# A change to a kernel

A Trainium2 kernel in Tile. Each change is traced through the code before it is run; then its result is given, and at the end why.

## The inputs

The reference program's inputs, by name, type and shape:

~~~text
x: float32 [4, 1024, 256]
ctx_768: float32 [4, 77, 192]
L0_attn_w_attn: float32 [768, 256]
L0_attn_w_proj: float32 [256, 256]
L0_xattn_Wq: float32 [256, 1024]
L0_xattn_Wk: float32 [192, 1024]
L0_xattn_Wv: float32 [192, 1024]
L0_xattn_Wo: float32 [1024, 256]
L0_xattn_bo: float32 [256]
L0_ffn_w_gate: float32 [1024, 256]
L0_ffn_w_up: float32 [1024, 256]
L0_ffn_w_down: float32 [256, 1024]
L1_attn_W: float32 [784, 256]
L1_xattn_Wq: float32 [256, 512]
L1_xattn_Wk: float32 [192, 512]
L1_xattn_Wv: float32 [192, 512]
L1_xattn_Wo: float32 [512, 256]
L1_xattn_bo: float32 [256]
L1_ffn_w_gate: float32 [704, 256]
L1_ffn_w_up: float32 [704, 256]
L1_ffn_w_down: float32 [256, 704]
~~~

## The kernel

This version passes the check below. Parts that the changes do not touch are left out, as marked.

~~~python
import math
from collections import deque
from contextlib import ExitStack
import numpy as np
import ml_dtypes
import concourse.bass as bass
import concourse.tile as tile
from concourse import mybir
from concourse._compat import with_exitstack
F32 = mybir.dt.float32
F32R = mybir.dt.float32r
BF = mybir.dt.bfloat16
# ... lines 13 to 15 left out
AX = mybir.AxisListType
PSUM = bass.MemoryType.PSUM
DRAM = bass.MemoryType.DRAM
B, T, C = 4, 1024, 256
NT = T // 128
# ... lines 21 to 27 stand in the diff
    c["ident"] = np.eye(128, dtype=np.float32)
# ... lines 29 to 36 stand in the diff
    t = np.arange(T) % 128
    for r in range(63):
        dl[0, 15 + r] = t == r + 1
        dl[1, 15 + r] = t == r + 65
    dl[0, 78] = t >= 64
    c["dl0"] = dl.astype(bf)
    dr = np.zeros((96, 4, 2, 128))
    ind = np.zeros((96, 4, 32))
    for p in range(3):
        for h in range(4):
            dr[3 + p * 4 + h, h] = -1.0
            ind[3 + p * 4 + h, h] = 1.0
    for r in range(63):
        dr[15 + r] = np.where(np.arange(128) % 64 < r + 1, NEG, 0.0)
    dr[78] = NEG
    c["dr0"] = dr.reshape(96, 1024).astype(bf)
# ... lines 53 to 91 stand in the diff
    def __init__(self, ctx, tc, ins, out, consts, nb=B):
        self.tc, self.nc = tc, tc.nc
        nc = self.nc
        self.i, self.c, self.out = ins, consts, out
        self.nb = nb
        self.cp = ctx.enter_context(tc.tile_pool(name="cp", bufs=1))
        self.sb = ctx.enter_context(tc.tile_pool(name="sb", bufs=1))
        self.ps = ctx.enter_context(tc.tile_pool(name="ps", bufs=1, space=PSUM))
        self.dr = ctx.enter_context(tc.tile_pool(name="dr", bufs=1, space=DRAM))
        self.n = 0
        self.const(("ident", F32))
        for nm, w, v in (("mhalf", NT, -0.5), ("ones", 128, 1.0), ("eps1", 1, 1e-7), ("magic", 1, self.MAGIC)):
            t = self.cp.tile([128, w], F32, name=nm)
            nc.gpsimd.memset(t, v)
            setattr(self, nm, t)
        self.X = {}
        self.absn = 0
        self.phase, self.turn = 0, {}
# ... lines 110 to 119 stand in the diff
        {"xn": "ot", "xX": "QS", "E": "V", "xph": "y0", "xpl": "y1", "wst": "P", "kh": "KS", "q4s": "VsJ", "ps": 0},
        {"xn": "DL0", "xX": "QS", "E": "V", "xph": "WAh", "xpl": "WAl", "wst": "P", "kh": "yTh", "q4s": "VsJ", "ps": 1},
        {"xn": "DL1", "xX": "KS", "E": "V", "xph": "qp", "xpl": "qp", "wst": "P", "kh": "yTl", "q4s": "VsJ", "ps": 1},
    )
    @staticmethod
    def lane(alt):
        return ("TB", "WB") if (alt or {}).get("ps") else ("T", "W")
    def t(self, shape, dt, tag, alt=None):
        self.n += 1
        tag = (alt or {}).get(tag, tag)
# ... lines 130 to 141 stand in the diff
            self.X[b, g] = self.t([128, 4, C], F32, "X")
            self.nc.sync.dma_start(self.X[b, g], v[g])
    def store_x(self, b, dst, g, t0=0, n=4):
        v = dst.rearrange("(g t p) c -> g p t c", g=2, p=128)
        self.nc.sync.dma_start(v[g][:, t0 : t0 + n], self.X[b, g][:, t0 : t0 + n])
    def xt(self, b, i):
        return self.X[b, i // 4][:, i % 4, :]
    def split_sb(self, h, l, src, eng=None):
# ... lines 150 to 152 left out
    evac_hl = split_sb
    def mm3(self, out, a, b, first=True, last=True):
        nc = self.nc
        seq = []
        for (ah, al), (bh, bl) in zip(a, b):
            seq += [(ah, bh), (ah, bl), (al, bh)]
        for n, (x, y) in enumerate(seq):
            nc.tensor.matmul(out, x, y, start=first and n == 0, stop=last and n == len(seq) - 1)
# ... lines 161 to 163 left out
        st = self.t([128, 4, 6], F32, "_lnst")[:, :n]
# ... lines 165 to 180 left out
    def ln(self, b, g, src=None, t0=0, n=4, alt=None):
        nc = self.nc
        xn = self.t([128, n if alt else 4, C], F32, "xn", alt)[:, :n]
        if src is None:
            x = self.X[b, g][:, t0 : t0 + n]
        else:
            x = xn
            nc.sync.dma_start(x, src.rearrange("(g t p) c -> g p t c", g=2, p=128)[g])
        rs, mb = self.stats(x)
        for i in range(n):
            nc.gpsimd.tensor_scalar(xn[:, i, :], x[:, i, :], mb[:, i : i + 1], rs[:, i : i + 1], ALU.add, ALU.mult)
# ... lines 192 to 202 stand in the diff
        h = self.t([128, 2, n], F32R, "WAh")
        l = self.t([128, 2, n], F32R, "WAl")
        for c in range(2):
            st = self.t([128, 1024], F32, "wst")
            nc.sync.dma_start(st[:, :n], src[c * 128 : (c + 1) * 128, :])
            if scale_cols:
                nc.vector.tensor_scalar(st[:, :scale_cols], st[:, :scale_cols], 0.25, None, ALU.mult)
# ... lines 210 to 220 left out
    def qkv(self, src, wd, nw, gl=None, w=None):
        nc = self.nc
        wh, wl = w or self.load_w(wd, nw)
        V, vv = [], []
# ... lines 225 to 231 stand in the diff
            vv.append(V[half][:, :, 0 : H * 17].rearrange("p t (h e) -> p t h e", e=17))
            nc.gpsimd.memset(V[half][:, :, H * 17 :], 0.0)
            nc.gpsimd.memset(vv[half][:, :, :, 16:17], 1.0)
            h = self.t([128, 2, 512], F32R, "yTh")
            l = self.t([128, 2, 512], F32R, "yTl")
            self.xT(xn, h, l, "Q")
# ... lines 238 to 364 stand in the diff
        r = self.t([128, 4, 4], F32, "_orec")
        nc.vector.reciprocal(r, pv[:, :, :, 16])
        nc.vector.tensor_tensor(
            y[ch][:, :, g * 64 : (g + 1) * 64].rearrange("p q (h e) -> p q h e", h=4),
            pv[:, :, :, 0:16],
            r.unsqueeze(3).to_broadcast([128, 4, 4, 16]),
            ALU.mult,
        )
    def proj_res(self, b, y):
        nc = self.nc
        w = self.t([128, 2, 2, 256], F32R, "WAh")
# ... lines 376 to 389 stand in the diff
            xs = self.X[b, jj // 2][:, (jj % 2) * 2 : (jj % 2) * 2 + 2, :].rearrange("p t c -> p (t c)")
            nc.vector.tensor_tensor(xs, xs, po, ALU.add)
# ... lines 392 to 408 stand in the diff
        for g in range(4):
# ... lines 410 to 417 stand in the diff
            f, a = pend.popleft()
            f(*a)
        self.load_x(b, self.i["x"][b])
        yield from self.proj_res(b, y)
    def prep_ctx(self):
        nc = self.nc
        self.MD, self.UD = [], []
        for u in range(3):
            self.MD.append(self.dr.tile([2, 128, 2, 4, 616], F32, name=f"MD{u}"))
            self.UD.append(self.dr.tile([2, 4, 616, 256], F32, name=f"UD{u}"))
# ... lines 428 to 434 left out
        st = self.t([128, 1024], F32, "wst")[:96, : 2 * 308].rearrange("p (c n) -> p c n", c=2)
# ... lines 436 to 439 left out
    def prep_x(self, u):
        nc = self.nc
        L, half = self.XU[u]
        if u != 1:
            self.load_ctx()
        k2 = 0
        for nm in ("Wk", "Wv"):
            for hg in range(2):
# ... lines 448 to 455 left out
                for q in range(2):
                    Wst = self.t([128, 2, 256], F32R, "xph" if k2 % 2 == 0 else "xpl")
                    k2 += 1
                    s2 = self.t([128, 1024], F32, "wst")[:, :512].rearrange("p (c n) -> p c n", c=2)
                    src = self.i[L + ("_Wq" if nm == "Wk" else "_Wo")]
# ... lines 461 to 470 left out
                    for e in range(2):
                        hh = hg * 4 + q * 2 + e
# ... lines 473 to 476 left out
                        if nm == "Wk":
                            for c in range(2):
                                pm = self.p("T")
# ... lines 480 to 482 left out
                        else:
                            us = self.t([77, 2, 4, 256], F32R, "R1")
                            for bb in range(2):
                                pm = self.p("T")
# ... lines 487 to 500 left out
    def XA(self, b, L, gs=(0, 1), alt=None):
        nc = self.nc
        T_, W_ = self.lane(alt)
# ... lines 504 to 506 left out
        for k, g in enumerate(gs):
            xn = self.ln(b, g, alt=alt)
# ... lines 509 to 512 left out
        for u in (0, 1) if L == 0 else (2,):
            if alt:
                M = [self.t([128, 2, 616], F32R, f"M{c}", alt) for c in range(2)]
                U = [self.t([128, 5, 256], F32R, f"U{t}", alt) for t in range(2)]
            else:
                M = self.t([128, 2, 2, 616], F32R, "R0")
                M = [M[:, c] for c in range(2)]
                U = self.t([128, 2, 5, 256], F32R, "R1")
                U = [U[:, t] for t in range(2)]
            for c in range(2):
                nc.sync.dma_start(M[c].bitcast(F32), self.MD[u][c, :, :, b, :])
            for t in range(2):
                nc.sync.dma_start(U[t][:, :4].bitcast(F32), self.UD[u][t, b, :512].rearrange("(c p) n -> p c n", p=128))
                nc.sync.dma_start(U[t][:104, 4].bitcast(F32), self.UD[u][t, b, 512:])
            def head(i):
                k = i - 4 * gs[0]
                tk = slice(k * 128, (k + 1) * 128)
# ... lines 530 to 537 stand in the diff
                    nc.vector.tensor_reduce(mx[:, g * 4 : g * 4 + 4], Sv, AX.X, ALU.max, negate=True)
                    for k in range(4):
                        n = g * 4 + k
                        nc.scalar.activation(E[:, n * 77 : (n + 1) * 77], Sv[:, k, :], AF.Exp, bias=mx[:, n : n + 1], accum_out=sm[:, n : n + 1])
                nc.vector.reciprocal(sm, sm)
                E8 = E[:, :616].rearrange("p (h k) -> p h k", k=77)
                nc.gpsimd.tensor_tensor(E8, E8, sm.unsqueeze(2).to_broadcast([128, 8, 77]), ALU.mult)
                return E
# ... lines 546 to 556 stand in the diff
                self.mm3(po[:, :256], [(ph[c], pl[c]) for c in cs], [(U[0][cs[c][0], c, :], U[1][cs[c][0], c, :]) for c in range(5)])
                nc.vector.tensor_tensor(self.xt(b, i), self.xt(b, i), po[:, :256], ALU.add)
            prev = None
            for i in range(4 * gs[0], 4 * gs[-1] + 4):
# ... lines 561 to 568 left out
    def prep_f0(self):
# ... lines 570 to 573 left out
        for n, nm in enumerate(("w_gate", "w_up", "w_down")):
            src = self.i["L0_ffn_" + nm]
# ... lines 576 to 601 left out
    def F0(self, b):
# ... lines 603 to 607 left out
        for g in range(2):
            xn = self.ln(b, g)
# ... lines 610 to 631 left out
            def up(i):
                hp = h2[:, i % 2]
                for n in range(4):
                    S = self.p("T")
# ... lines 636 to 657 left out
            def down(i, a, hq):
# ... lines 659 to 663 left out
                po = self.p("W")
# ... lines 665 to 683 left out
    def a1_gates(self, gl):
# ... lines 685 to 690 left out
        nc.scalar.activation(ab, ab, AF.Exp, scale=-1.0)
        nc.scalar.activation(ab, ab, AF.Ln, bias=1.0)
        nc.vector.scalar_tensor_tensor(l2, g2, 0.0, ab, ALU.min, ALU.subtract)
        ps = self.p("D")
# ... lines 695 to 708 left out
        W = self.dr.tile([4, 3, 32, 128], BF, tag="locd", name=f"locd_{self.n}", bufs=2)
        for g in range(4):
            nc.sync.dma_start(W[g].rearrange("p r n -> r p n"), lp[g * 32 : (g + 1) * 32])
        DL = [self.t([96, T], BF, f"DL{s}") for s in range(2)]
        for s in range(2):
            nc.sync.dma_start(DL[s], self.c["dl0"][s])
        DU = self.t([128, 4, 256], F32, "y0").rearrange("p a b -> p (a b)")
        DR = DU[:96, 0:512].bitcast(BF)
# ... lines 717 to 729 left out
    def a1_main(self, b, V, dr, gt, cs):
        nc = self.nc
        ew, W, DL, DR, ub = gt
        Ds, O, st = {}, {}, {}
        chunks = [(g, c) for g in range(4) for c in cs]
        def load_gates(g, c, new):
            if new:
                for s in range(2):
                    nc.sync.dma_start(DL[s][3:15], W[g].rearrange("p (h j) n -> (p h) (j n)", h=4))
            nc.sync.dma_start(DR[0:3].rearrange("k h j t -> k h (j t)"), W[g].rearrange("p (h j) n -> p h (j n)", h=4)[:, :, c * 256 : c * 256 + 256])
        def local(g, k):
            S = self.p("D")
            nc.tensor.matmul(S, self.ind, DL[0][:, k * 512 : (k + 1) * 512], start=True, stop=True)
# ... lines 743 to 755 stand in the diff
            q0 = max(j, 2 * c) * 128
            w = (2 * c + 2) * 128 - q0
            P = self.t([128, 4, 256], F32, "P")
            i0 = max(j + 1, 2 * c)
            ni = 2 * c + 2 - i0
            Vs = None
            if ni:
                Vs = self.t([128, 2, 83], F32, "VsJ")
                nc.gpsimd.memset(Vs[:, :ni, 68:83], 0.0)
                o = self.eo(j) + i0 - j - 1
                nc.gpsimd.tensor_tensor(
                    Vs[:, :ni, 0:68].rearrange("p i (h e) -> p i h e", h=4),
                    V[j // 4][:, j % 4, g * 68 : g * 68 + 68].rearrange("p (h e) -> p h e", h=4).unsqueeze(1).to_broadcast([128, ni, 4, 17]),
# ... lines 769 to 785 stand in the diff
                Pd = P[:, :, 256 - w : 384 - w]
                nc.gpsimd.tensor_tensor(Pd, Pd, Ds[g, c][:, j - 2 * c], ALU.mult)
            return P, Vs, i0
        def pv(g, c, j, P, Vs, i0):
            if j == 2 * c:
                O[g, c] = self.p("O")
            Oc = O[g, c]
            fin = (c > 0 and j == 2 * c - 1) or (c == 0 and j == 1)
            for i in range(max(j, 2 * c), 2 * c + 2):
                c0 = (i - 2 * c) * 128
                for hh in range(4):
                    h = g * 4 + hh
                    r = slice(hh * 32, hh * 32 + 32)
                    if i == j:
                        lhs, o0 = V[j // 4][:, j % 4, h * 17 : h * 17 + 32], 256 + c0
                    else:
                        lhs, o0 = Vs[:, i - i0, hh * 17 : hh * 17 + 32], c0
                    nc.tensor.matmul(Oc[r, o0 : o0 + 128], lhs, P[:, hh, c0 : c0 + 128], start=j == 2 * c and i == 2 * c, stop=fin and i == 2 * c + 1)
            if fin:
                out(g, c)
        def out(g, c):
            Oc = O[g, c]
            a = 128 if c == 0 else 0
            ot = self.t([128, 512], F32, "ot")[:, :256]
# ... lines 810 to 814 left out
            for j in range(2):
                nc.tensor.transpose(ps[:, j * 128 : (j + 1) * 128], ot[:, j * 128 : (j + 1) * 128], self.ident)
            pv_ = ps.rearrange("p (q h e) -> p q h e", q=2, h=4)
            r = self.t([128, 2, 4], F32, "_orec")
            nc.vector.reciprocal(r, pv_[:, :, :, 16])
            y = self.t([128, 2, 4, 16], F32, "yy")
            nc.vector.tensor_tensor(y, pv_[:, :, :, 0:16], r.unsqueeze(3).to_broadcast([128, 2, 4, 16]), ALU.mult)
            xv = self.X[b, c // 2][:, (c % 2) * 2 : (c % 2) * 2 + 2, g * 64 : (g + 1) * 64]
# ... lines 823 to 829 stand in the diff
            units = [2 * c, 2 * c + 1] + list(range(2 * c))
            nxt = chunks[n + 1] if n + 1 < len(chunks) else None
# ... lines 832 to 838 stand in the diff
                pend.append((g, c, j) + scores(g, c, j))
                if len(pend) > self.LAG1:
                    pv(*pend.popleft())
                if need and (pend[0][0], pend[0][1] // 2) == need:
# ... lines 843 to 853 left out
    def A1_front(self, b):
        gl = self.t([128, NT, H], F32, "g_lt")
        V, dr = yield from self.qkv(self.xs[b] if b in self.xs else self.i["x"][b], self.wa1, 784, gl)
        self.ready[1, b] = V, dr, gl
    def A1(self, b, after=(), cs=(0, 1, 2, 3)):
        if (1, b) in self.ready:
            V, dr, gl = self.ready.pop((1, b))
# ... lines 861 to 865 left out
    def fp4(self, x, nb, guard, alt=None):
# ... lines 867 to 882 left out
    KD = ((0, 128), (128, 128), (256, 128), (384, 128), (512, 96), (608, 96))
    def prep_f1(self):
# ... lines 885 to 887 left out
        for n, nm in enumerate(("w_gate", "w_up")):
            src = self.i["L1_ffn_" + nm].rearrange("(t p) k -> p t k", p=88)
# ... lines 890 to 919 left out
    def F1(self, b, groups=((0, 4), (4, 4)), alt=None, keep=None):
        nc = self.nc
        T_, W_ = self.lane(alt)
# ... lines 923 to 931 left out
        for t0, nt in groups:
            g = t0 // 4
            xn = self.ln(b, g, t0=t0 % 4, n=nt, alt=alt)
# ... lines 935 to 939 left out
            self.xT(xn, h, l, T_)
            yield
            def up(i):
                tk = slice(i * 128, (i + 1) * 128)
                hp = self.t([128, 704], F32, "E", alt)
# ... lines 945 to 952 stand in the diff
                            nc.vector.scalar_tensor_tensor(th, th, 1.0, S, ALU.add, ALU.mult)
                        else:
                            nc.scalar.activation(uu, S, AF.Copy)
                        yield
                    nc.gpsimd.tensor_tensor(hp[:, q * 352 : (q + 1) * 352], th, uu, ALU.mult)
                self.fp4(hp[:, 0:704], 44, 2e-12, alt)
                yield
                return (hp,)
# ... lines 961 to 971 stand in the diff
                cs = [(slice(0, n), slice(c * 128, (c + 1) * 128)) for c, (_, n) in enumerate(self.KD)]
                self.mm3(po[:, :256], [(hh[c], hl2[c]) for c in cs], [(d1[0][cs[c][0], c, :], d1[1][cs[c][0], c, :]) for c in range(6)])
                xr = self.X[b, g][:, t0 % 4 + i, :]
                nc.vector.scalar_tensor_tensor(xr, po[:, :256], 0.5, xr, ALU.mult, ALU.add)
# ... lines 976 to 997 left out
def run_all(g):
    for _ in g:
        pass
# ... lines 1001 to 1003 left out
def take(g, n):
    for _ in range(n):
        if next(g, g) is g:
            return
        yield
def weave(a, na, b, nb):
    live = {0: (a, na), 1: (b, nb)}
    done = [0, 0]
    while live:
        k = min(live, key=lambda k: done[k] / live[k][1])
        try:
            next(live[k][0])
            done[k] += 1
        except StopIteration:
            del live[k]
        yield
def spill(K, b):
    K.n += 1
    K.xs[b] = K.dr.tile([T, C], F32, name=f"xs{b}")
    for g in range(2):
        K.store_x(b, K.xs[b], g)
    yield
def schedule(K, nb):
    K.prep_a0()
    preps = chain(K.prep_x(0), K.prep_p0(), K.prep_x(1), K.prep_f0())
# ... lines 1029 to 1035 stand in the diff
        if b == 0:
# ... lines 1037 to 1043 stand in the diff
        if b + 1 < nb:
            run_all(weave(K.A1(b, K.A1_front(b + 1)), 108, side, 85 if b == 0 else 68))
        else:
            run_all(weave(K.A1(b, (), (0, 1)), 26, K.XA(b - 1, 1), 20))
            run_all(weave(K.A1(b, (), (2, 3)), 60, zip2(K.F1(b - 1), K.XA(b, 1, (0,), K.XL)), 62))
    b = nb - 1
# ... lines 1050 to 1052 left out
def parts(K, phases, nb):
    ph = phases[0]
    if ph == "A0":
        K.prep_a0()
        run_all(K.prep_p0())
    elif ph in ("X0", "X1"):
        K.prep_ctx()
        for u in (0, 1) if ph == "X0" else (2,):
            run_all(K.prep_x(u))
# ... lines 1062 to 1068 stand in the diff
        run_all(K.prep_f1())
    if ph == "F0":
        K.const(("identb", BF))
    if ph == "A0":
        run_all(K.A0_front(0))
# ... lines 1074 to 1091 left out
def decoder_kernel(ctx, tc, ins, consts, out, phases=None, nb=B):
    K = Kern(ctx, tc, ins, out, consts, nb=nb)
# ... lines 1094 to 1099 left out
def prepare(inputs):
    arrays = {}
    for name in _INS:
# ... lines 1103 to 1106 left out
        if name == "ctx_768":
            a = a.reshape(B * 77, 192).T
        if name in _TRANS:
            a = a.T
        arrays[name] = np.ascontiguousarray(a)
    return arrays
# ... lines 1113 to 1119 stand in the diff
    feed = {f"in_{k}": v for k, v in arrays.items()}
    feed.update({f"c_{k}": v for k, v in consts.items()})
    return feed
def kernel(**inputs):
    import concourse.bacc as _bacc
    from concourse.bass_utils import run_bass_kernel_spmd as _run
# ... lines 1126 to 1129 left out
~~~

## The check

Each version is built for the chip and then run in the instruction-level simulator with its race detector on. The run must end, and the outputs must be finite and agree with the reference within bounds. A version can fail by a data race, a semaphore race, a deadlock, NaN or inf, wrong values, a read of memory that it has not written, or a refusal by the build. The simulator fills memory that was never written with NaN and refuses most reads of bytes that still belong to an earlier tile. Tile gives a tile its slot at its first write; tiles of one tag take their slots in the order in which the code first writes them, while other ready work may be reordered; a deadlock over slots is found when the kernel is built.

## Change 1, to the kernel above

~~~diff
--- before.py
+++ after.py
@@ -21,7 +21,9 @@
 H = 16
 D = 16
 NEG = -30000.0
-ABS_ACT = (1, 5)
+def round12(x):
+    m, e = np.frexp(np.asarray(x, np.float64))
+    return np.ldexp(np.round(m * 4096.0), e - 12)
 def const_arrays():
     bf = ml_dtypes.bfloat16
     c = {}
@@ -29,8 +31,11 @@
     c["identb"] = np.eye(128).astype(bf)
     q = np.arange(128)[:, None]
     k = np.arange(128)[None, :]
-    c["maskb"] = np.where(k > q, NEG, 0.0).astype(bf)
-    c["maskTb"] = np.ascontiguousarray(c["maskb"].T)
+    r = (np.arange(128) % 64)[:, None, None] + 64 * np.arange(2)[None, :, None]
+    col = np.arange(128)[None, None, :]
+    c["id64"] = np.where(col == r, 1.0, 0.0).astype(bf)
+    c["mk64"] = np.where(col > r, NEG, 0.0).astype(bf)
+    c["mkT64"] = np.where(col < r, NEG, 0.0).astype(bf)
     c["tri"] = np.where(q <= k, 1.0, 0.0).astype(np.float32)
     dl = np.zeros((2, 96, T))
     dl[:, 0:3] = 1.0
@@ -53,39 +58,29 @@
     c["ind"] = ind.reshape(96, 128).astype(bf)
     start = 2.0 ** (-(2.0 ** (-(math.log2(H) - 3))))
     sl = np.array([start * start**i for i in range(H)], dtype=np.float32)
-    parts = []
-    r = sl.astype(np.float64)
-    for _ in range(3):
-        p = r.astype(bf)
-        parts.append(p)
-        r = r - p.astype(np.float64)
-    pos = np.arange(T)
-    hi = (pos // 8 * 8).astype(np.float64)
-    lo = (pos % 8).astype(np.float64)
-    rq = np.zeros((H, 12, T), np.float64)
-    rk = np.zeros((H, 14, T), np.float64)
+    s1 = round12(sl)
+    s2 = round12(sl.astype(np.float64) - s1)
+    pos = np.arange(T, dtype=np.float64)
+    rq = np.zeros((H, 4, T))
+    rk = np.zeros((H, 6, T))
     for h in range(H):
-        r = 0
-        for p in parts:
-            s = float(p[h])
-            for w in (hi, lo):
-                rq[h, r], rk[h, r] = s, w
-                rq[h, r + 1], rk[h, r + 1] = w, -s
-                r += 2
-        rk[h, 12:] = 1.0
-    c["alq"] = np.ascontiguousarray(rq.transpose(1, 0, 2)).astype(bf)
-    c["alk"] = np.ascontiguousarray(rk.transpose(1, 0, 2)).astype(bf)
+        for p, v in enumerate((s1[h], s2[h])):
+            rq[h, 2 * p], rk[h, 2 * p] = v, pos
+            rq[h, 2 * p + 1], rk[h, 2 * p + 1] = pos, -v
+        rk[h, 4:] = 1.0
+    c["alq"] = np.ascontiguousarray(rq.reshape(4, 2, 2, 4, T).transpose(2, 3, 0, 1, 4)).astype(np.float32)
+    c["alk"] = np.ascontiguousarray(rk.reshape(4, 2, 2, 6, T).transpose(2, 3, 0, 1, 4)).astype(np.float32)
     return c
-NF0, NP0, NS0 = 10, 8, 30
+NF0, NP0, NS0 = 8, 8, 30
 NS1 = (95, 76, 85)
 class Kern:
     MAGIC = 12582912.0
-    LAG0, LAG1 = 2, 2
+    LAG0, LAG1 = 1, 2
     GQ, NQ = (2, 2, 2, 2), (12, 12, 12, 12)
-    NW = ((25, 25, 38, 38),) * 4
+    NW = ((24, 24, 36, 26),) * 4
     def const(self, *names):
         for nm, dt in names:
-            t = self.cp.tile([96 if nm == "ind" else 128, 128], dt, name=nm)
+            t = self.cp.tile(list(self.c[nm].shape), dt, name=nm)
             self.nc.sync.dma_start(t, self.c[nm])
             setattr(self, nm, t)
     XU = (("L0_xattn", 0), ("L0_xattn", 1), ("L1_xattn", 0))
@@ -110,10 +105,7 @@
         self.xs = {}
         self.ready = {}
     BUFS = {"X": 4, "V": 4, "QS": 2, "KS": 2, "P": 4, "ot": 2, "q4s": 2, "qr": 2, "VsJ": 3, "wst": 2, "E": 2, "kh": 1, "qp": 2, "EX": 2}
-    BANKS = (
-        {"S": (0, 1), "M": (2, 3), "M0": (0, 1, 2, 3), "Q": (2, 3), "U": (0,), "D": (0, 1), "O": (7,), "T": (4, 5, 6), "W": (4, 5, 6)},
-        {"S": (0, 1, 2, 3), "Q": (0, 1, 2, 3), "U": (0, 1, 2, 3), "D": (0, 1, 2, 3), "O": (7,), "T": (4, 5, 6), "W": (4, 5, 6), "TB": (0, 1, 2, 3), "WB": (0, 1, 2, 3)},
-    )
+    SLOTS = {**{r: ("A", "B") for r in ("S", "M", "Q", "U", "D", "TB", "WB")}, "O": (7,), "T": (4, 5, 6), "W": (4, 5, 6)}
     XL = {"xX": "yTh", "R2": "yTl", "M0": "WAh", "M1": "WAl", "U0": "qp", "U1": "qp", "E": "EX", "xph": "qr", "xpl": "qr"}
     FL = (
         None,
@@ -130,12 +122,22 @@
         if tag[0] == "_":
             return self.sb.tile(shape, dt, tag=tag, name=f"s{tag}_{self.n}", bufs=2)
         return self.sb.tile(shape, dt, tag=tag, name=f"{tag}_{self.n}", bufs=self.BUFS.get(tag, 1))
+    def pp(self, tag):
+        self.n += 1
+        slots = self.SLOTS[tag]
+        self.turn[slots] = self.turn.get(slots, -1) + 1
+        k = slots[self.turn[slots] % len(slots)]
+        return self.ps.tile([128, 1 if k in (4, 5, 6, 7) else 2, 512], F32, tag=f"B{k}", name=f"{tag}_{self.n}", bufs=1)
     def p(self, tag):
-        self.n += 1
-        banks = self.BANKS[self.phase][tag]
-        self.turn[banks] = self.turn.get(banks, -1) + 1
-        k = banks[self.turn[banks] % len(banks)]
-        return self.ps.tile([128, 512], F32, tag=f"B{k}", name=f"{tag}_{self.n}", bufs=1)
+        return self.pp(tag)[:, 0]
+    def banks(self, tag):
+        left = []
+        def one():
+            if not left:
+                t = self.pp(tag)
+                left.extend(t[:, k] for k in range(t.shape[1]))
+            return left.pop(0)
+        return one
     def load_x(self, b, src):
         v = src.rearrange("(g t p) c -> g p t c", g=2, p=128)
         for g in range(2):
@@ -192,11 +194,13 @@
         return xn
     def xT(self, xn, h, l, tag="T"):
         n = xn.shape[1]
-        for c in range(2):
-            ps = self.p(tag)
-            for j in range(n):
-                self.nc.tensor.transpose(ps[:, j * 128 : (j + 1) * 128], xn[:, j, c * 128 : (c + 1) * 128], self.ident)
-            self.evac_hl(h[:, c, :], l[:, c, :], ps[:, : n * 128])
+        nb = 2 if self.SLOTS[tag][0] == "A" else 1
+        for c0 in range(0, 2, nb):
+            ps = self.pp(tag)
+            for c in range(nb):
+                for j in range(n):
+                    self.nc.tensor.transpose(ps[:, c, j * 128 : (j + 1) * 128], xn[:, j, (c0 + c) * 128 : (c0 + c + 1) * 128], self.ident)
+            self.evac_hl(h[:, c0 : c0 + nb, :], l[:, c0 : c0 + nb, :], ps[:, :, : n * 128])
     def prep_w(self, src, n, name, scale_cols=None):
         nc = self.nc
         d = self.dr.tile([2, 128, 2, n], F32, name=name)
@@ -225,7 +229,10 @@
         dr = []
         for c in range(2):
             self.n += 1
-            dr.append(self.dr.tile([8, 128, T], BF, tag=f"dr{c}", name=f"dr{c}_{self.n}", bufs=2))
+            if gl is None:
+                dr.append(self.dr.tile([2, 2, 128, T], F32, tag=f"dq{c}", name=f"dq{c}_{self.n}", bufs=2))
+            else:
+                dr.append(self.dr.tile([8, 128, T], BF, tag=f"dr{c}", name=f"dr{c}_{self.n}", bufs=2))
         for half in range(2):
             xn = self.ln(None, half, src, alt={"xn": "X"} if self.phase == 0 else None)
             V.append(self.t([128, 4, H * 17 + 15], F32, "V"))
@@ -238,127 +245,152 @@
             yield
             hs = slice(half * 512, (half + 1) * 512)
             for c in range(2):
-                pt = self.t([128, 6, 512], BF, "qp")
+                bank = self.banks("Q")
+                pt = None
                 for s in range(2):
-                    ps = self.p("Q")
+                    ps = bank()
                     o = s * 256 + c * 128
                     self.mm3(ps, [(wh[:, k, o : o + 128], wl[:, k, o : o + 128]) for k in range(2)], [(h[:, k, :], l[:, k, :]) for k in range(2)])
-                    r = self.t([128, 512], F32, "qr")
-                    nc.scalar.activation(pt[:, 5 * s], ps, AF.Copy)
-                    nc.vector.tensor_tensor(r, ps, pt[:, 5 * s], ALU.subtract)
-                    nc.gpsimd.tensor_scalar(pt[:, 1 + 3 * s], r, 1.0, 1.0, ALU.mult, ALU.mult)
-                    nc.gpsimd.tensor_tensor(pt[:, 2 + s], r, pt[:, 1 + 3 * s], ALU.subtract)
+                    if gl is None:
+                        pt = self.t([128, 2, 512], F32R, "qp")
+                        self.evac_hl(pt[:, 0], pt[:, 1], ps)
+                        nc.sync.dma_start(dr[c][s, :, :, hs].rearrange("t p n -> p t n"), pt.bitcast(F32))
+                    else:
+                        if s == 0:
+                            pt = self.t([128, 6, 512], BF, "qp")
+                        r = self.t([128, 512], F32, "qr")
+                        nc.scalar.activation(pt[:, 5 * s], ps, AF.Copy)
+                        nc.vector.tensor_tensor(r, ps, pt[:, 5 * s], ALU.subtract)
+                        nc.gpsimd.tensor_scalar(pt[:, 1 + 3 * s], r, 1.0, 1.0, ALU.mult, ALU.mult)
+                        nc.gpsimd.tensor_tensor(pt[:, 2 + s], r, pt[:, 1 + 3 * s], ALU.subtract)
                     yield
-                d = dr[c]
-                nc.sync.dma_start(d[1:7, :, hs].rearrange("t p n -> p t n"), pt)
-                nc.sync.dma_start(d[0::7, :, hs].rearrange("t p n -> p t n"), pt[:, 0::5])
+                if gl is not None:
+                    d = dr[c]
+                    nc.sync.dma_start(d[1:7, :, hs].rearrange("t p n -> p t n"), pt)
+                    nc.sync.dma_start(d[0::7, :, hs].rearrange("t p n -> p t n"), pt[:, 0::5])
             n = 256 if gl is None else 272
-            for e in range(4):
-                ps = self.p("Q")
-                i = half * 4 + e
-                tk = slice(e * 128, (e + 1) * 128)
-                self.mm3(ps[:, :n], [(h[:, k, tk], l[:, k, tk]) for k in range(2)], [(wh[:, k, 512 : 512 + n], wl[:, k, 512 : 512 + n]) for k in range(2)])
-                nc.scalar.activation(vv[half][:, e, :, 0:16], ps[:, :256].rearrange("p (h e) -> p h e", h=H), AF.Copy)
+            for e0 in range(0, 4, 2):
+                ps = self.pp("Q")
+                for k2 in range(2):
+                    tk = slice((e0 + k2) * 128, (e0 + k2 + 1) * 128)
+                    self.mm3(ps[:, k2, :n], [(h[:, k, tk], l[:, k, tk]) for k in range(2)], [(wh[:, k, 512 : 512 + n], wl[:, k, 512 : 512 + n]) for k in range(2)])
+                nc.scalar.activation(vv[half][:, e0 : e0 + 2, :, 0:16], ps[:, :, :256].rearrange("p t (h e) -> p t h e", h=H), AF.Copy)
                 if gl is not None:
-                    nc.scalar.activation(gl[:, i, :], ps[:, 256:272], AF.Copy)
+                    i = half * 4 + e0
+                    nc.scalar.activation(gl[:, i : i + 2, :], ps[:, :, 256:272], AF.Copy)
                 yield
         return V, dr
-    def stacks(self, g, dr, alibi):
-        nc = self.nc
-        QS = self.t([110, 4, T], BF, "QS")
-        KS = self.t([110, 4, T], BF, "KS")
+    def stacks(self, g, dr):
+        nc = self.nc
+        QS = self.t([96, 4, T], BF, "QS")
+        KS = self.t([96, 4, T], BF, "KS")
         c, o = g // 2, (g % 2) * 4
         for st, t0 in ((QS, (1, 0)), (KS, (4, 5))):
             for r in range(2):
                 v = dr[c][t0[r] : t0[r] + 3].rearrange("t (d h) n -> (t d) h n", h=8)
                 nc.sync.dma_start(st[r * 48 : r * 48 + 48], v[:, o : o + 4, :])
-        if alibi:
-            nc.sync.dma_start(QS[96:108], self.c["alq"][:, g * 4 : g * 4 + 4, :])
-            nc.sync.dma_start(KS[96:110], self.c["alk"][:, g * 4 : g * 4 + 4, :])
+        return QS, KS
+    def pair_stacks(self, g, dr):
+        nc = self.nc
+        QS = self.t([128, 2, T], F32R, "QS")
+        KS = self.t([128, 2, T], F32R, "KS")
+        c, o = g // 2, (g % 2) * 4
+        for s, st in enumerate((QS, KS)):
+            v = dr[c][s].rearrange("t (d h) n -> (t d) h n", h=8)
+            for e in range(2):
+                r = 64 * e
+                hv = v[:, o + e : o + e + 3 : 2, :]
+                nc.sync.dma_start(st[r + 16 * s : r + 16 * s + 32].bitcast(F32), hv)
+                d = r + 32 - 32 * s
+                nc.sync.dma_start(st[d : d + 16].bitcast(F32), hv[0:16])
+        for e in range(2):
+            r = 64 * e + 48
+            nc.sync.dma_start(QS[r : r + 4], self.c["alq"][e, :, g])
+            nc.sync.dma_start(KS[r : r + 6], self.c["alk"][e, :, g])
         return QS, KS
     def prep_a0(self):
         self.wa0 = self.prep_w(self.i["L0_attn_w_attn"], 768, "wa0", 256)
-        self.const(("identb", BF), ("maskb", BF), ("maskTb", BF))
+        self.const(("identb", BF), ("id64", BF), ("mk64", BF), ("mkT64", BF))
     def prep_p0(self):
         self.wp0 = self.prep_w(self.i["L0_attn_w_proj"], 256, "wp0")
         self.const(("tri", F32), ("ind", BF))
         yield
-    def a0_max(self, st, mt, tag="M"):
+    def mask(self, S, m, cols):
+        for half, (a, b) in enumerate(cols):
+            for e in range(2):
+                r = slice(64 * e, 64 * e + 64)
+                self.nc.tensor.matmul(S[:, e, a:b], self.id64[r, half], m[r, half, a:b], start=False, stop=half == 1)
+    def a0_max(self, st, mt):
         nc = self.nc
         QS, KS = st
-        def unit(pieces, diag, out):
-            S = self.p(tag)
-            n = len(pieces)
-            w = pieces[0][3] - pieces[0][2]
-            st_ = 512 // n
-            Sv = S.rearrange("p (n k) -> p n k", n=n)
-            for x, (hh, i, k0, k1) in enumerate(pieces):
-                nc.tensor.matmul(Sv[:, x, 0:w], QS[:108, hh, i * 128 : (i + 1) * 128], KS[:108, hh, k0:k1], start=x == 0, stop=not diag and x == n - 1)
+        def unit(pr, i, k0, k1, slot):
+            S = self.pp("M")
+            w = k1 - k0
+            diag = k1 == (i + 1) * 128
+            rows = [slice(64 * e, 64 * e + 52) for e in range(2)]
+            for e, r in enumerate(rows):
+                nc.tensor.matmul(S[:, e, 0:w], QS[r, pr, i * 128 : (i + 1) * 128], KS[r, pr, k0:k1], start=True, stop=not diag)
             if diag:
-                r = self.maskb if n == 1 else self.maskb.unsqueeze(1).to_broadcast([128, n, 128])
-                o = Sv[:, 0, w - 128 : w] if n == 1 else Sv[:, :, w - 128 : w]
-                nc.tensor.matmul(o, self.identb, r, start=False, stop=True)
-            nc.vector.tensor_reduce(out, Sv[:, :, 0:w], AX.X, ALU.max)
-        for part in range(2):
-            b0 = part * 4
-            yield unit([(hh, b0, part * 512, part * 512 + 128) for hh in range(4)], True, mt[:, :, b0])
-            for p in range(2):
-                yield unit([(p * 2 + e, b0 + 1, part * 512, part * 512 + 256) for e in range(2)], True, mt[:, p * 2 : p * 2 + 2, b0 + 1])
-            for i in (2, 3):
-                for hh in range(4):
-                    yield unit([(hh, b0 + i, part * 512, part * 512 + (i + 1) * 128)], True, mt[:, hh, b0 + i : b0 + i + 1])
+                self.mask(S[:, :, w - 128 : w], self.mk64, ((0, 128), (64, 128)))
+            nc.vector.tensor_reduce(mt[:, :, pr, slot], S[:, :, 0:w], AX.X, ALU.max)
+        for i in range(4):
+            for pr in range(2):
+                yield unit(pr, i, 0, (i + 1) * 128, i)
         for i in range(4, 8):
-            for hh in range(4):
-                yield unit([(hh, i, 0, 512)], False, mt[:, hh, 4 + i : 5 + i])
-        nc.vector.tensor_tensor(mt[:, :, 4:8], mt[:, :, 4:8], mt[:, :, 8:12], ALU.max)
+            for pr in range(2):
+                yield unit(pr, i, 512, (i + 1) * 128, i)
+                yield unit(pr, i, 0, 512, 4 + i)
+        nc.vector.tensor_tensor(mt[:, :, :, 4:8], mt[:, :, :, 4:8], mt[:, :, :, 8:12], ALU.max)
     def a0_put_max(self, st, mt):
         nc = self.nc
         ps = self.p("M")
         m8 = self.t([128, 4, 8], F32, "_m8")
-        nc.vector.tensor_scalar(m8, mt[:, :, 0:8], -1.0, None, ALU.mult)
+        nc.vector.tensor_scalar(m8.rearrange("p (e r) i -> p e r i", e=2), mt[:, :, :, 0:8], -1.0, None, ALU.mult)
         nc.tensor.transpose(ps[:32, :128], m8.rearrange("p h i -> p (h i)"), self.ident)
-        pr = self.t([32, 2, 128], BF, "VsJ")
-        nc.scalar.activation(pr[:, 0, :], ps[:32, :128], AF.Copy)
-        nc.vector.tensor_tensor(pr[:, 1, :], ps[:32, :128], pr[:, 0, :], ALU.subtract)
-        for p in range(2):
-            nc.sync.dma_start(st[0][108 + p : 109 + p].rearrange("o h (i n) -> o (h i) n", n=128), pr[:, p, :])
+        pm = self.t([32, 2, 128], F32R, "ot")
+        self.evac_hl(pm[:, 0, :], pm[:, 1, :], ps[:32, :128])
+        for e in range(2):
+            for p in range(2):
+                r = 64 * e + 52 + p
+                nc.sync.dma_start(st[0][r : r + 1].rearrange("o a (i n) -> o (a i) n", n=128).bitcast(F32), pm[e * 16 : e * 16 + 16, p, :].bitcast(F32))
     def a0_main(self, st, V, y, g, O, pend):
         nc = self.nc
-        units = [(c, j) for c in range(4) for j in range(2 * c + 2)]
+        QS, KS = st
         def scores(c, j):
-            q0 = max(j, 2 * c) * 128
-            w = (2 * c + 2) * 128 - q0
-            dg = j >= 2 * c
-            P = self.t([128, 4, 256], F32, "P")
-            for p in range(2):
-                S = self.p("S").rearrange("p (h k) -> p h k", h=2)
+            q0 = max(j * 128, c * 512)
+            w = (c + 1) * 512 - q0
+            Ps = []
+            for pr in range(2):
+                P = self.t([128, 2, 512], F32, "P")
+                S = self.pp("S")
                 for e in range(2):
-                    hh = 2 * p + e
-                    nc.tensor.matmul(S[:, e, 0:w], st[1][:110, hh, j * 128 : (j + 1) * 128], st[0][:110, hh, q0 : q0 + w], start=e == 0, stop=not dg and e == 1)
-                if dg:
-                    nc.tensor.matmul(S[:, :, 0:128], self.identb, self.maskTb.unsqueeze(1).to_broadcast([128, 2, 128]), start=False, stop=True)
-                nc.scalar.activation(P[:, 2 * p : 2 * p + 2, 256 - w :], S[:, :, 0:w], AF.Exp)
-            return P, 256 - w
-        def pv(c, j, P, o0):
-            if c % 2 == 0 and j == 0:
+                    r = slice(64 * e, 64 * e + 54)
+                    nc.tensor.matmul(S[:, e, 0:w], KS[r, pr, j * 128 : (j + 1) * 128], QS[r, pr, q0 : q0 + w], start=True, stop=j < 4 * c)
+                if j >= 4 * c:
+                    self.mask(S, self.mkT64, ((0, 64), (0, 128)))
+                nc.scalar.activation(P[:, :, 512 - w :], S[:, :, 0:w], AF.Exp)
+                Ps.append(P)
+            return Ps, 512 - w
+        def pv(c, j, Ps, o0):
+            if j == 0:
                 O[0] = self.p("O")
-            o = (c % 2) * 256
             for hh in range(4):
                 h = g * 4 + hh
-                nc.tensor.matmul(O[0][hh * 32 : hh * 32 + 32, o + o0 : o + 256], V[j // 4][:, j % 4, h * 17 : h * 17 + 32], P[:, hh, o0:], start=c % 2 == 0 and j == 0, stop=c % 2 == 1 and j == 2 * c + 1)
-            if c % 2 == 1 and j == 2 * c + 1:
-                self.o_out(O[0], y, g, c // 2)
-        for c, j in units:
-            pend.append((pv, (c, j) + scores(c, j)))
-            if len(pend) > self.LAG0:
-                f, a = pend.popleft()
-                f(*a)
-            yield
+                nc.tensor.matmul(O[0][hh * 32 : hh * 32 + 32, o0:], V[j // 4][:, j % 4, h * 17 : h * 17 + 32], Ps[hh // 2][:, hh % 2, o0:], start=j == 0, stop=j == 4 * c + 3)
+            if j == 4 * c + 3:
+                self.o_out(O[0], y, g, c)
+        for c in range(2):
+            for j in range(4 * c + 4):
+                pend.append((pv, (c, j) + scores(c, j)))
+                if len(pend) > self.LAG0:
+                    f, a = pend.popleft()
+                    f(*a)
+                yield
     def o_out(self, O, y, g, ch):
         nc = self.nc
         ot = self.t([128, 512], F32, "ot")
         nc.scalar.activation(ot, O, AF.Copy)
-        ps = self.p("U")[:, :512]
+        ps = self.p("U")
         for j in range(4):
             nc.tensor.transpose(ps[:, j * 128 : (j + 1) * 128], ot[:, j * 128 : (j + 1) * 128], self.ident)
         pv = ps.rearrange("p (q h e) -> p q h e", q=4, h=4)
@@ -376,14 +408,15 @@
         for t in range(2):
             nc.sync.dma_start(w[:, t].bitcast(F32), self.wp0[t])
         for jj in range(4):
-            ps = self.p("Q")[:, :512]
+            bank = self.banks("Q")
+            ps = bank()
             for c in range(2):
                 for j in range(2):
                     nc.tensor.transpose(ps[:, (c * 2 + j) * 128 : (c * 2 + j + 1) * 128], y[jj // 2][:, (jj % 2) * 2 + j, c * 128 : (c + 1) * 128], self.ident)
             h = self.t([128, 2, 256], F32R, "yTh")
             l = self.t([128, 2, 256], F32R, "yTl")
             self.evac_hl(h.rearrange("p c n -> p (c n)"), l.rearrange("p c n -> p (c n)"), ps)
-            po = self.p("Q")[:, :512]
+            po = bank()
             for j in range(2):
                 s = slice(j * 128, (j + 1) * 128)
                 self.mm3(po[:, j * 256 : (j + 1) * 256], [(h[:, k, s], l[:, k, s]) for k in range(2)], [(w[:, 0, k, :], w[:, 1, k, :]) for k in range(2)])
@@ -392,17 +425,17 @@
             yield
     def A0_front(self, b, w=None):
         V, dr = yield from self.qkv(self.i["x"][b], self.wa0, 768, w=w)
-        st = self.stacks(0, dr, True)
-        mt = self.t([128, 4, 12], F32, "_mt")
-        yield from self.a0_max(st, mt, "M0" if b == 0 else "M")
+        st = self.pair_stacks(0, dr)
+        mt = self.t([128, 2, 2, 12], F32, "_mt")
+        yield from self.a0_max(st, mt)
         self.a0_put_max(st, mt)
         self.ready[0, b] = V, dr, st
     def A0(self, b, after):
         V, dr, st = self.ready.pop((0, b))
         y = [self.t([128, 4, C], F32, f"y{k}") for k in range(2)]
         def nxt(g, box):
-            box.append(self.stacks(g, dr, True))
-            mt = self.t([128, 4, 12], F32, "_mt")
+            box.append(self.pair_stacks(g, dr))
+            mt = self.t([128, 2, 2, 12], F32, "_mt")
             yield from self.a0_max(box[0], mt)
             self.a0_put_max(box[0], mt)
         O, pend = {}, deque()
@@ -410,8 +443,8 @@
             box = []
             side = nxt(g + 1, box) if g < 3 else after
             if g == self.GQ[b]:
-                side = weave(side, 28, take(after, self.NQ[b]), self.NQ[b])
-            yield from weave(self.a0_main(st, V, y, g, O, pend), 20, side, self.NW[b][g])
+                side = weave(side, 24, take(after, self.NQ[b]), self.NQ[b])
+            yield from weave(self.a0_main(st, V, y, g, O, pend), 12, side, self.NW[b][g])
             if g < 3:
                 st = box[0]
         while pend:
@@ -530,8 +563,9 @@
                 E = self.t([128, 616 if alt else 704], F32, "E", alt)
                 mx = self.t([128, 8], F32, "_xmx")
                 sm = self.t([128, 8], F32, "_xsm")
+                bank = self.banks(T_)
                 for g in range(2):
-                    S = self.p(T_)[:, :308]
+                    S = bank()[:, :308]
                     hs = slice(g * 308, (g + 1) * 308)
                     self.mm3(S, [(h[:, c, tk], l[:, c, tk]) for c in range(2)], [(M[c][:, 0, hs], M[c][:, 1, hs]) for c in range(2)])
                     Sv = S.rearrange("p (h k) -> p h k", k=77)
@@ -546,11 +580,12 @@
             def tail(i, E):
                 ph = self.t([128, 640 if alt else 768], F32R, "xph", alt)[:, :640]
                 pl = self.t([128, 640 if alt else 768], F32R, "xpl", alt)[:, :640]
-                pt = self.p(W_)
+                bank = self.banks(W_)
+                pt = bank()
                 for c in range(4):
                     nc.tensor.transpose(pt[:, c * 128 : (c + 1) * 128], E[:, c * 128 : (c + 1) * 128], self.ident)
                 self.evac_hl(ph[:, :512], pl[:, :512], pt)
-                po = self.p(W_)
+                po = bank()
                 nc.tensor.transpose(po[:104, 256:384], E[:, 512:616], self.ident)
                 self.evac_hl(ph[:104, 512:], pl[:104, 512:], po[:104, 256:384])
                 cs = [(slice(0, 128 if c < 4 else 104), slice(c * 128, (c + 1) * 128)) for c in range(5)]
@@ -743,13 +778,13 @@
             nc.scalar.activation(ub, S, AF.Exp)
         def decay(g, c):
             Dt = self.t([128, 2, 4, 128], F32, "y1")
+            pd = self.pp("D").rearrange("p k (h t) -> p k h t", h=4)
             for k in range(2):
                 j = 2 * c + k
-                pd = self.p("D").rearrange("p (h t) -> p h t", h=4)
                 for s in range(2):
                     q = slice(s * 64, s * 64 + 64)
-                    nc.tensor.matmul(pd[:, :, q], DL[s][:, j * 128 : (j + 1) * 128], DR[:, :, k, q], start=s == 0, stop=s == 1)
-                nc.scalar.activation(Dt[:, k], pd, AF.Exp)
+                    nc.tensor.matmul(pd[:, k, :, q], DL[s][:, j * 128 : (j + 1) * 128], DR[:, :, k, q], start=s == 0, stop=s == 1)
+            nc.scalar.activation(Dt, pd, AF.Exp)
             Ds[g, c] = Dt
         def scores(g, c, j):
             hs = slice(g * 4, g * 4 + 4)
@@ -769,17 +804,15 @@
                     ew[:, o : o + ni, hs].unsqueeze(3).to_broadcast([128, ni, 4, 17]),
                     ALU.mult,
                 )
-            for p in range(2):
-                S = self.p("S").rearrange("p (h k) -> p h k", h=2)
-                for e in range(2):
-                    hh = 2 * p + e
-                    nc.tensor.matmul(S[:, e, 0:w], st[g][1][:96, hh, j * 128 : (j + 1) * 128], st[g][0][:96, hh, q0 : q0 + w], start=e == 0, stop=e == 1)
-                Pv = P[:, 2 * p : 2 * p + 2, 256 - w :]
-                self.absn += 1
-                if self.absn % 8 in ABS_ACT:
-                    nc.scalar.activation(Pv, S[:, :, 0:w], AF.Abs)
-                else:
-                    nc.vector.tensor_reduce(Pv, S[:, :, 0:w].unsqueeze(3), AX.X, ALU.max, apply_absolute_value=True)
+            S = self.pp("S").rearrange("p b (h k) -> p (b h) k", h=2)
+            for hh in range(4):
+                nc.tensor.matmul(S[:, hh, 0:w], st[g][1][:96, hh, j * 128 : (j + 1) * 128], st[g][0][:96, hh, q0 : q0 + w], start=hh % 2 == 0, stop=hh % 2 == 1)
+            Pv = P[:, :, 256 - w :]
+            self.absn += 1
+            if self.absn % 4 == 1:
+                nc.scalar.activation(Pv, S[:, :, 0:w], AF.Abs)
+            else:
+                nc.vector.tensor_reduce(Pv, S[:, :, 0:w].unsqueeze(3), AX.X, ALU.max, apply_absolute_value=True)
             Pw = P[:, :, 256 - w :]
             nc.scalar.activation(Pw, Pw, AF.Square, bias=self.eps1)
             if j >= 2 * c:
@@ -823,7 +856,7 @@
             nc.gpsimd.tensor_tensor(xv, xv, y.rearrange("p q h e -> p q (h e)"), ALU.add)
         pend = deque()
         need = None
-        st[0] = self.stacks(0, dr, False)
+        st[0] = self.stacks(0, dr)
         load_gates(0, cs[0], True)
         decay(0, cs[0])
         for n, (g, c) in enumerate(chunks):
@@ -832,7 +865,7 @@
             if nxt and nxt[0] == g:
                 load_gates(*nxt, False)
             if c == cs[0] and g < 3:
-                st[g + 1] = self.stacks(g + 1, dr, False)
+                st[g + 1] = self.stacks(g + 1, dr)
             if c % 2 == 0:
                 need = (g, c // 2)
             for m, j in enumerate(units):
@@ -945,8 +978,9 @@
                 for q in range(2):
                     tu = self.t([128, 1024], F32, "wst", alt)
                     th, uu = tu[:, 0:352], tu[:, 512:864]
+                    bank = self.banks(T_)
                     for n in range(2):
-                        S = self.p(T_)[:, :352]
+                        S = bank()[:, :352]
                         self.mm3(S, [(h[:, c, tk], l[:, c, tk]) for c in range(2)], [(g1[0][:, c, 2 * q + n, :], g1[1][:, c, 2 * q + n, :]) for c in range(2)])
                         if n == 0:
                             nc.scalar.activation(th, S, AF.Tanh, scale=0.5)
@@ -961,11 +995,12 @@
             def down(i, hp):
                 hh = self.t([128, 768], F32R, "xph", alt)
                 hl2 = self.t([128, 768], F32R, "xpl", alt)
-                pt = self.p(W_)
+                bank = self.banks(W_)
+                pt = bank()
                 for c in range(4):
                     nc.tensor.transpose(pt[:, c * 128 : (c + 1) * 128], hp[:, c * 128 : (c + 1) * 128], self.ident)
                 self.evac_hl(hh[:, :512], hl2[:, :512], pt)
-                po = self.p(W_)
+                po = bank()
                 for c in range(2):
                     nc.tensor.transpose(po[:96, 256 + c * 128 : 384 + c * 128], hp[:, 512 + c * 96 : 608 + c * 96], self.ident)
                 self.evac_hl(hh[:96, 512:], hl2[:96, 512:], po[:96, 256:])
@@ -1029,7 +1064,7 @@
     front = K.A0_front(0, K.kept)
     run_all(take(front, NF0))
     K.prep_ctx()
-    run_all(weave(front, 44 - NF0, take(preps, NP0), NP0))
+    run_all(weave(front, 38 - NF0, take(preps, NP0), NP0))
     more = {1: K.prep_x(2), 2: K.prep_a1(), 3: K.prep_f1()}
     for b in range(nb):
         seg = K.A0(b, K.A0_front(b + 1) if b + 1 < nb else K.A1_front(0))
@@ -1037,7 +1072,7 @@
             side, n = preps, NS0
         else:
             side, n = chain(K.XA(b - 1, 0), K.F0(b - 1), spill(K, b - 1), more[b]), NS1[b - 1]
-        run_all(weave(seg, 196, side, n))
+        run_all(weave(seg, 162, side, n))
     K.phase = 1
     for b in range(nb):
         side = chain(K.XA(nb - 1, 0), K.F0(nb - 1), spill(K, nb - 1)) if b == 0 else chain(K.XA(b - 1, 1), K.F1(b - 1))
@@ -1062,7 +1097,7 @@
     elif ph == "F0":
         run_all(K.prep_f0())
     elif ph == "A1":
-        K.const(("identb", BF), ("maskTb", BF), ("tri", F32), ("ind", BF))
+        K.const(("identb", BF), ("tri", F32), ("ind", BF))
         run_all(K.prep_a1())
         K.phase = 1
     else:
@@ -1113,7 +1148,7 @@
 def build(nc, arrays, phases=None, nb=B):
     consts = const_arrays()
     ins = {k: nc.dram_tensor(f"in_{k}", v.shape, mybir.dt.from_np(v.dtype), kind="ExternalInput").ap() for k, v in arrays.items()}
-    cs = {k: nc.dram_tensor(f"c_{k}", v.shape, mybir.dt.from_np(v.dtype), kind="ExternalInput").ap() for k, v in consts.items()}
+    cs = {k: nc.dram_tensor(f"c_{k}", v.shape, F32R if k in ("alq", "alk") else mybir.dt.from_np(v.dtype), kind="ExternalInput").ap() for k, v in consts.items()}
     out = nc.dram_tensor("out", (nb, T, C), F32, kind="ExternalOutput").ap()
     with tile.TileContext(nc, schedule_with_timeline_sim=True) as tc:
         decoder_kernel(tc, ins, cs, out, phases=phases, nb=nb)
~~~

### Trace

1. The hunks in order.
- Constants: `ABS_ACT` goes, `round12` comes; `maskb`/`maskTb` become `id64`, `mk64`, `mkT64` of [128, 2, 128]. `alq` becomes [2, 4, 4, 2, T] and `alk` [2, 6, 4, 2, T], fp32.
- `LAG0` 1, `NW`, `NF0` and weave counts change; `const` takes its shape from the array.
- `BANKS` becomes `SLOTS`; `pp` gives tiles of two banks (tags BA, BB) or one (B4 to B7); `banks` hands out the banks of one tile.
- `xT`, `qkv`, `proj_res`, XA `head`/`tail` and F1 `up`/`down` use the pairs.
- `qkv` for layer 0 writes F32R hi/lo parts to the new DRAM tag `dq{c}`. `pair_stacks` builds QS/KS as [128, 2, T] F32R.
- `a0_max`, `a0_put_max`, `a0_main` use heads at partitions 0 and 64.
- A1: `decay` and `scores` use one pair tile each.
- `build` declares `alq` and `alk` as F32R DRAM inputs.

2. PSUM total. BA and BB take 2 banks each, B4, B5, B6 and B7 one each, so 4 + 4 = 8 banks, all at bufs=1. The pair is 1024 fp32 = 4096 bytes, and `t[:, k]` is exactly one bank. This fits.

3. Do two row tiles meet in one bank? In `unit`, head e reads partitions 64e to 64e+51 and writes `S[:, e, 0:w]`, so row tile 0 writes bank 0 and row tile 64 writes bank 1. `mask` takes `r = slice(64 * e, 64 * e + 64)` and writes `S[:, e, a:b]`, again row tile e in bank e. The Trainium skill (PSUM) warns that different row tiles may not access one bank at the same time; here they never share one. Closed by the index `e` on the output.

4. Mask arithmetic. `id64[k, half, m]` is 1 at m = k % 64 + 64*half. Half 0 fills output rows 0 to 63 and half 1 rows 64 to 127. For `mk64` (col > r), rows 64 and up need only columns 65 to 127, inside (64, 128). For `mkT64` (col < r), rows 0 to 63 need columns below 63, inside (0, 64), and the others fit in (0, 128). In `scores` with j >= 4c, q0 = j*128, so the diagonal block is columns 0 to 127. All mask matmuls have start=False after a start=True over 0:w, so they add. Values are right.

5. Stack rows. `dr[c][s]` is [2, 128, T]; `v` is 32 rows (t d). QS at r: rows 0-31 hold q hi and q lo, and `d = r + 32` holds q hi again. KS: rows 16-47 hold k hi and k lo, and `d = r + 0` holds k hi. Products: 0-15 qh*kh, 16-31 ql*kh, 32-47 qh*kl. Slope rows are 48-51, and KS 52-53 are ones. QS 52-53 come from `a0_put_max`. `a0_max` reads 52 rows and `scores` 54, so nothing unwritten is read; rows 54 to 63 are never named.

6. Head order. `o + e : o + e + 3 : 2` with o = 4, e = 1 gives 5 and 7, so pr = 0, 1 and head 2*pr + e. `alq` reshaped (4, 2, 2, 4, T) is g, pr, e, row, and the transpose (2, 3, 0, 1, 4) gives e, row, g, pr; `[e, :, g]` is [4, 2, T], matching `QS[r : r + 4]`. `Ps[hh // 2][:, hh % 2]` agrees.

7. Maxima. `mt[:, :, pr, slot]` is [128, 2] over e. `m8` in (e r) order transposes to row e*16 + pr*8 + i. `pm[e * 16 : e * 16 + 16, p, :]` therefore lands in (a i) order with a = pr. The final max joins slots 4:8 with 8:12, all written by the i = 4..7 loop.

8. `a0_main`. c = 1, j = 0: q0 = 512, w = 512, o0 = 0. j = 5: q0 = 640, w = 384, o0 = 128. j = 7: w = 128, o0 = 384. start is at j == 0 over all 512 columns in each quadrant; stop is at 4c + 3. Each unit writes two P tiles; with LAG0 = 1, four are live before the oldest `pv`, equal to `"P": 4`. No slot is needed before it can be freed.

9. Pair tiles held over a yield. In `qkv`, bank 0 of tile A is written, `yield` follows, and `a0_main` may open B and then A again. Does that second A block the first one's bank 1 work? Its first write waits for the release. The bank 1 matmul reads only `wh`, `wl`, `h`, `l`, and its evacuation goes to a `qp` or `qr` tile whose earlier holders end in this same generator. That is other ready work that may go ahead, so no cycle closes. F1 `up` holds a pair over a yield too, with `tu` already open, and needs no new tile.

10. A1. `S` rearranged to (b h) puts hh 0, 1 in bank 0 and 2, 3 in bank 1; start at hh % 2 == 0 clears each bank once, and hh 1 and 3 overwrite on clear bits in disjoint columns. `decay` does the same per k, with s = 0 first. One reader crosses two banks, which the Trainium skill (advanced details) allows. Correct.

11. Evacuation shapes in `xT`: for Q, nb = 2, h[:, 0:2, :] against ps[:, :, :512]; for T, nb = 1 with a size-1 middle dim. `split_sb` has its body left out; the shapes agree. The last uses of `maskTb` that are printed are gone.

12. SBUF. QS is 4*1024*2 = 8192 bytes before and 2*1024*4 = 8192 after. P stays 4096. `qp` is at most 6144 as before. Three constants of 512 bytes replace two of 256, so growth is 1024 bytes. Small.

13. The legality of the new DMAs. `pt.bitcast(F32)` goes to an F32 DRAM tile: plain. `st[r + 16 * s : ...].bitcast(F32)` from F32: plain. `a0_put_max` casts both sides to F32 with `.bitcast(F32)`: plain. Then come `nc.sync.dma_start(QS[r : r + 4], self.c["alq"][e, :, g])` and `nc.sync.dma_start(KS[r : r + 6], self.c["alk"][e, :, g])`, with no bitcast. QS and KS are F32R, and `build` makes the source F32R. Are equal names enough to make it a plain copy?

14. The Trainium skill (DMA: Bandwidth & Descriptors) states that a float32r source is read as float32, so a DMA with a float32r destination always counts as a cast, that a cast is possible only on the GpSimd software path, and that this is enforced at build time. Both lines issue from `nc.sync`, a hardware-path queue. Declaring the DRAM side F32R does not help, since the source side is read as float32. Every other printed DMA touching an F32R tile, such as `M[c].bitcast(F32)` and `w[:, t].bitcast(F32)`, bitcasts it, so no printed line shows the plain form being accepted. The lines are traced in the first `pair_stacks(0, dr)` of `A0_front`, in every full build.

15. Weighing. Banks, slots, rows, masks and accumulation groups all close. The one open place is the F32R destination on the sync queue in `pair_stacks`, met while the kernel is being built and independent of schedule. The remaining doubt is whether the builder treats an equal F32R pair as a copy after all, since the F32R declaration looks purposeful. The forecast is a refusal by the build at the `alq` DMA.

Verdict before the run: the build refuses it (chance of passing: 34 in 100).

### Result

The version was refused by the build.

~~~text
ValueError: only gpsimd can initiate dmas that cast (dtypes that differ, or float32r to float32r), but attempted to cast in_=AP(tensor=DRamTensorHandle(name='c_alq', shape=VecI64([2, 4, 4, 2, 1024]), dtype=dt.float32r, base_partition=0, manual_sbuf_range=None, manual_base_name=None, donated_from=None), offset=0, ap=[[8192, 4], [1024, 2], [1, 1024]], const_val=None, runtime_checks=(), dep_tracking_offset=None) to out=AP(tensor=Tile(name='QS_59_396', shape=VecI64([128, 2, 1024]), dtype=dt.float32r, base_partition=0, manual_sbuf_range=None, manual_base_name=None, donated_from=None), offset=98304, ap=[[2048, 4], [1024, 2], [1, 1024]], const_val=None, runtime_checks=(), dep_tracking_offset=None)
  line 1034, in run_all: for _ in g:
  line 1050, in weave: next(live[k][0])
  line 428, in A0_front: st = self.pair_stacks(0, dr)
  line 308, in pair_stacks: nc.sync.dma_start(QS[r : r + 4], self.c["alq"][e, :, g])
~~~

## Trying a fix

Step 14 found it: the message's `c_alq` and `QS_59_396`, both float32r, are the `nc.sync` copy into `QS[r : r + 4]`; its offset 98304 is row 48. The `alk` copy has the same slip. Both destinations need the float32 view, and `build` the plain source.

~~~diff
--- before.py
+++ after.py
@@ -306,6 +306,6 @@
         for e in range(2):
             r = 64 * e + 48
-            nc.sync.dma_start(QS[r : r + 4], self.c["alq"][e, :, g])
-            nc.sync.dma_start(KS[r : r + 6], self.c["alk"][e, :, g])
+            nc.sync.dma_start(QS[r : r + 4].bitcast(F32), self.c["alq"][e, :, g])
+            nc.sync.dma_start(KS[r : r + 6].bitcast(F32), self.c["alk"][e, :, g])
         return QS, KS
     def prep_a0(self):
@@ -1149,5 +1149,5 @@
     consts = const_arrays()
     ins = {k: nc.dram_tensor(f"in_{k}", v.shape, mybir.dt.from_np(v.dtype), kind="ExternalInput").ap() for k, v in arrays.items()}
-    cs = {k: nc.dram_tensor(f"c_{k}", v.shape, F32R if k in ("alq", "alk") else mybir.dt.from_np(v.dtype), kind="ExternalInput").ap() for k, v in consts.items()}
+    cs = {k: nc.dram_tensor(f"c_{k}", v.shape, mybir.dt.from_np(v.dtype), kind="ExternalInput").ap() for k, v in consts.items()}
     out = nc.dram_tensor("out", (nb, T, C), F32, kind="ExternalOutput").ap()
     with tile.TileContext(nc, schedule_with_timeline_sim=True) as tc:
~~~

Both copies become float32 to float32, the form that `M[c].bitcast(F32)` and the other rows of `pair_stacks` already use. The bytes, shapes and space totals stay the same, and the slopes and positions are already short enough for F32R. The refusal came early in the build, so the pair tiles held over a `yield`, the slot order and the values are still untried; that is the main risk. A pass is more likely than not. Chance of passing: 71 in 100.

The patched version was refused by the build.

~~~text
DOES NOT COMPILE: [INTERNAL_ERROR] [NCC_INLA001] Unhandled exception with message: === BIR verification failed ===
Reason: Instruction output is consumed by FP32r matmult I-412 but is not rounded to FP32r
Instruction: I-407
Opcode: DMACopy
Instruction Source: (DMACopy: I-407)Source Kernel "kernel:"File "kernel.py",line 309
Output index: 0
Argument AP:
Access Pattern: [[2048,6],[1,2048]]
Offset: 98304
Memory Location: {KS_60_397}@SB<0,130816>(128x8192)#Internal DebugInfo: <KS_60_397||[128, 2, 1024]>
[cut]
~~~

### A second try, on top of the first

The cast refusal of the first try is gone, but its patch fell short: a float32 view does not make the bytes rounded. The build now says that DMACopy I-407, line 309, feeds FP32r matmult I-412 unrounded. Offset 98304 over a row step of 2048 is row 48, and 6 rows are the `alk` rows of `KS_60_397`. Their source is a kernel input that no instruction rounded; the `alq` rows have the same source. The `hv` copies into the same KS are traced earlier with the same float32 views and are not named; their bytes come from F32R `pt` through DRAM. So the tables have to take that route: an engine writes them as F32R once in `prep_a0`, and a DRAM tile keeps them. An engine copy straight into rows 48 or 112 would start inside a quadrant. The message's end is cut.

~~~diff
--- before.py
+++ after.py
@@ -306,10 +306,19 @@
         for e in range(2):
             r = 64 * e + 48
-            nc.sync.dma_start(QS[r : r + 4].bitcast(F32), self.c["alq"][e, :, g])
-            nc.sync.dma_start(KS[r : r + 6].bitcast(F32), self.c["alk"][e, :, g])
+            nc.sync.dma_start(QS[r : r + 4].bitcast(F32), self.al["alq"][e, :, g])
+            nc.sync.dma_start(KS[r : r + 6].bitcast(F32), self.al["alk"][e, :, g])
         return QS, KS
     def prep_a0(self):
         self.wa0 = self.prep_w(self.i["L0_attn_w_attn"], 768, "wa0", 256)
         self.const(("identb", BF), ("id64", BF), ("mk64", BF), ("mkT64", BF))
+        self.al = {}
+        for nm, rows in (("alq", 4), ("alk", 6)):
+            n = rows * 16
+            src = self.t([128, 1024], F32, "wst")[:n]
+            self.nc.sync.dma_start(src, self.c[nm].rearrange("e r g p n -> (e r g p) n"))
+            rnd = self.t([128, 1024], F32R, "P")[:n]
+            self.nc.vector.tensor_scalar(rnd, src, 1.0, None, ALU.mult)
+            self.al[nm] = self.dr.tile([2, rows, 4, 2, T], F32, tag=f"{nm}r", name=f"{nm}r", bufs=1)
+            self.nc.sync.dma_start(self.al[nm].rearrange("e r g p n -> (e r g p) n"), rnd.bitcast(F32))
     def prep_p0(self):
         self.wp0 = self.prep_w(self.i["L0_attn_w_proj"], 256, "wp0")
~~~

The tables now follow the route of `dq`: F32R engine output, DRAM, float32 view. They fill 64 and 96 rows of 1024 elements, 4096 bytes a row, which the `wst` and `P` slots already hold, so no on-chip space is added. Rounding leaves the 12-bit values as they are. The run and the race detector are still untried, and a further build rule may wait behind this one. Chance of passing: 73 in 100.

The patched version passed the check.

The last run confirms that the rounded tables, kept in DRAM, satisfy both build rules, that the slot order holds in the build and that the values hold in the simulator; the patched version was not run on a chip. The patch cures the fault for the check. It adds two loads, two VectorE copies and two stores in `prep_a0`, and gives up no part of the change. "have to take that route" is too strong: a gpsimd DMA that casts was not run. "The cast refusal of the first try" is the one that change 1 met; the first try removed it and met the rounding rule instead.

## Why change 1 failed

Two build rules decide the case. First, only gpsimd may start a DMA that casts, and float32r to float32r counts as one. The message of change 1 gives this rule, and the Trainium skill (DMA: Bandwidth & Descriptors) agrees.

Second, a DMA from a kernel input through a float32 view does not count as rounded to FP32r, and the build refuses it when an FP32r matmul reads the tile that it writes. The message of the first try shows this rule. By itself, a float32 view on a copy from a float32 kernel input meets the first rule only.

Before the change neither rule touched these lines: QS, KS, `alq` and `alk` were all bf16, so the sync copies were plain and no F32R matmul read them.

On a chip. The build refuses this version, so no program exists and nothing reaches a chip.

The trace in hindsight. Step 14 decided the first refusal, after step 13 asked whether equal F32R names make a plain copy. It named the form, the queue, the rule and `A0_front`. The result settles the doubt in step 15: the builder does treat the equal F32R pair as a cast. The trace named no second fault. Step 14 looked at the views of the other F32R loads, but not at which instruction had rounded their bytes, and the first try then ran into that rule. Recounted against the code, these hold: 4 + 4 = 8 banks (step 2), stack rows 0 to 53 (step 5), four P tiles live at `LAG0` 1 (step 8) and 1024 bytes of constants (step 12). Step 11 rested on the left-out body of `split_sb`, and step 9 argued from tile holders without a full schedule. The patched version keeps those lines and passed.

To carry over. When a change moves data into float32r tiles by DMA, check each such DMA's queue and both dtypes as written: on any queue but gpsimd's, equal float32r types are still refused as a cast. Check also which instruction rounds the values to float32r before a matmul reads them: a float32 view of the tile makes a copy from a float32 source plain but rounds nothing.
